# A change to a kernel

A Trainium2 kernel in raw Bass. Each change is traced through the code before it is run; then its result is given, and at the end why.

## The inputs

From the reference program:

~~~python
kernel_name = 'mk_gnn_preln_d4_gnn_r8_1f9471'
~~~

The reference program's inputs, by name, type and shape:

~~~text
x: float32 [6250, 128]
src: int32 [100000]
dst: int32 [100000]
edge_attr_128: float32 [100000, 128]
edge_attr_4: float32 [100000, 4]
edge_type_16: int32 [100000]
edge_type_3: int32 [100000]
L0_gnn_W_edge: float32 [4, 128, 128]
L0_gnn_b_edge: float32 [4, 128]
L0_gnn_W_ih: float32 [384, 128]
L0_gnn_W_hh: float32 [384, 128]
L0_gnn_b_ih: float32 [384]
L0_gnn_b_hh: float32 [384]
L1_gnn_u: float32 [16, 1]
L1_gnn_W1: float32 [513, 512]
L1_gnn_b1: float32 [512]
L1_gnn_W2: float32 [512, 128]
L1_gnn_b2: float32 [128]
L2_gnn_q_w1: float32 [128, 768]
L2_gnn_q_b1: float32 [768]
L2_gnn_q_w2: float32 [768, 128]
L2_gnn_q_b2: float32 [128]
L2_gnn_c1_wrel: float32 [3, 128, 768]
L2_gnn_c1_wroot: float32 [128, 768]
L2_gnn_c1_b: float32 [768]
L2_gnn_c2_wrel: float32 [3, 768, 128]
L2_gnn_c2_wroot: float32 [768, 128]
L2_gnn_c2_b: float32 [128]
L2_gnn_lin_w: float32 [128, 128]
L2_gnn_lin_b: float32 [128]
L3_gnn_W1: float32 [16, 4, 32, 32]
L3_gnn_root1: float32 [128, 128]
L3_gnn_bias1: float32 [128]
L3_gnn_W2: float32 [16, 4, 32, 32]
L3_gnn_root2: float32 [128, 128]
L3_gnn_bias2: float32 [128]
~~~

## The kernel

This version passes the check below. Parts that the changes do not touch are left out, as marked.

~~~python
import math
from contextlib import ExitStack
import concourse.bass as bass
from concourse import mybir
F32 = mybir.dt.float32
I32 = mybir.dt.int32
U8 = mybir.dt.uint8
BF16 = mybir.dt.bfloat16
ALU = mybir.AluOpType
ACT = mybir.ActivationFunctionType
P = 128
D = 128
N = 6250
E = 100000
BLOCKS = math.ceil(N / P)
LAST = N - (BLOCKS - 1) * P
PAIR = 2 * P
STEPS = math.ceil(N / PAIR)
NB = 2 * STEPS
NP = NB * P
J = 16
GROUPS = math.ceil(E / (P * J))
TAIL = (E - (GROUPS - 1) * P * J) // J
EC = GROUPS * J
# ... lines 25 to 36 stand in the diff
RT = T16 + T3
H1, H2 = 512, 768
C1, C2 = H1 // P, H2 // P
SRC_BITS, LO_BITS = 13, 8
LO_AT, E4_AT, E3_AT, E16_AT = 13, 21, 23, 25
class Count:
    def __init__(self, sem, unit=1):
        self.sem, self.unit, self.base = sem, unit, 0
    def at(self, n):
        return n * self.unit + self.base
    def done(self, n):
        self.base += n * self.unit
def stepped(eng, total, unroll, step, peel=1):
    turns = total // unroll - peel
# ... lines 51 to 57 left out
def cut(i, n):
    return slice(i, i + n) if isinstance(i, int) else bass.ds(i, n)
def first(i, n):
    return isinstance(i, int) and i < n
def build(nc, a, out):
    ctx = ExitStack()
    sems = {}
    def sem(name, unit=1):
        if name not in sems:
            sems[name] = Count(ctx.enter_context(nc.semaphore(name)), unit)
        return sems[name]
    names = {}
    def sb(name, shape, dt=F32, to=None):
        names[name] = names.get(name, 0) + 1
        name += f"_{names[name]}" if names[name] > 1 else ""
        return (to or ctx).enter_context(nc.sbuf_tensor(name, shape, dt))
    ds = bass.ds
    with ctx:
        edge_list = nc.dram_tensor("edge_list", [SLOTS, 1], I32, kind="Internal").ap()
        attr_rows = nc.dram_tensor("attr_rows", [SLOTS, ROW], F32, kind="Internal").ap()
# ... lines 78 to 82 left out
        hT = sb("hT", [P, NP])
        big = sb("big", [P, 3 * NP])
        sumT = big[:, 0:NP]
# ... lines 86 to 92 stand in the diff
        block_dst = sb("block_dst", [1, T], I32)
        block_src = sb("block_src", [1, T], I32)
        attr_count = sb("attr_count", [P, NB])
        rel_inv = sb("rel_inv", [P, NB, RT])
        iota = sb("iota", [P, T3 * P])
        ident = sb("ident", [P, P])
        ones = sb("ones", [P, P])
        mean_w = sb("mean_w", [P, P])
        pidx = sb("pidx", [P, 1])
        eps = sb("eps", [P, 1])
        ps = ctx.enter_context(nc.psum_tensor("ps", [P, 8, 512], F32))
        def grouped(ap, width=1):
# ... lines 105 to 113 left out
        bufs = {}
# ... lines 115 to 120 left out
        def norm_pe(pe, add=False):
# ... lines 122 to 145 left out
            def step(i, s):
                act.wait_ge(n_dev.sem, n_dev.at(i + 1))
                if not first(i, 2):
                    act.wait_ge(n_var.sem, n_var.at(i - 1))
                act.activation(bufs["sq"][:, s, :], bufs["dev"][:, s, :], ACT.Square).then_inc(n_sq.sem, 1)
                if not first(i, 1):
                    deviation(i - 1, 1 - s)
            stepped(act, STEPS, 2, step, peel=2)
            deviation(STEPS - 1, (STEPS - 1) % 2)
        def norm_dve(v, add=False):
            def output(j, s):
# ... lines 157 to 159 left out
                v.scalar_tensor_tensor(hT[:, col(j)], bufs["dev"][:, s, :], 0.0, bufs["sd"][:, s, :],
                                       ALU.max, ALU.mult).then_inc(n_out.sem, 1)
# ... lines 162 to 174 left out
        def norm_over(add=False):
# ... lines 176 to 180 left out
        def table_pe(pe, i, s, w, width):
# ... lines 182 to 184 left out
            for j in range(2):
                h = bufs["h"][:, s, j * P:(j + 1) * P]
                if w is None:
                    last = pe.transpose(ps[:, 4 + 2 * s + j, 0:P], h, ident[:])
                else:
                    last = nc.tensor.matmul(ps[:, 4 + 2 * s + j, 0:width], lhsT=h, rhs=w, start=True, stop=True)
            last.then_inc(t_mm.sem, 1)
        def table_dve(v, i, s, bias, width):
            v.wait_ge(t_mm.sem, t_mm.at(i + 1))
            if not first(i, 2):
                v.wait_ge(t_dma[s].sem, (i - s) * 8 + t_dma[s].base)
            for j in range(2):
                to, rows = bufs["rows"][:, s, j, :], ps[:, 4 + 2 * s + j, 0:width]
                last = v.tensor_copy(to, rows) if bias is None else v.tensor_tensor(to, rows, bias, ALU.add)
            last.then_inc(t_ev.sem, 1)
        def table_store(eng, i, s, table, width):
            eng.wait_ge(t_ev.sem, t_ev.at(i + 1))
            eng.dma_start(table.rearrange("(b p r) d -> p b (r d)", p=P, r=width // D)[:, cut(2 * i, 2), :],
                          bufs["rows"][:, s, :, :]).then_inc(t_dma[s].sem, 16)
        def table_stored(eng):
            for s in range(2):
                eng.wait_ge(t_dma[s].sem, t_dma[s].at((STEPS + 1 - s) // 2))
# ... lines 207 to 211 left out
        def table_rows(v, chain, at, mask, r):
            chain(v.tensor_scalar(idx[:], words[:], (1 << SRC_BITS) - 1, None, ALU.bitwise_and))
            if r > 1:
                chain(v.tensor_scalar(tmp_i1[:], words[:], at, mask, ALU.logical_shift_right, ALU.bitwise_and))
                chain(v.scalar_tensor_tensor(idx[:], idx[:], float(r), tmp_i1[:], ALU.mult, ALU.add))
        done_chain = [0]
        l0 = ctx.enter_context(ExitStack())
        type3 = sb("type3", [P, T], F32, l0)
        type16 = sb("type16", [P, T], F32, l0)
        gate_w = sb("gate_w", [P, 10, P], F32, l0)
        edge_w = gate_w[:, 6:10, :].rearrange("p t o -> p (t o)")
        edge_bias = sb("edge_bias", [P, T4 * D], F32, l0)
# ... lines 224 to 229 stand in the diff
            with ExitStack() as ph2:
                dst_i = sb("dst_i", [P, EC], I32, ph2)
                src_i = sb("src_i", [P, EC], I32, ph2)
                word = sb("word", [P, EC], I32, ph2)
                tmp_i = sb("tmp_i", [P, EC], I32, ph2)
                tmp2_i = sb("tmp2_i", [P, EC], I32, ph2)
                addr_dst = sb("addr_dst", [P, EC], I32, ph2)
# ... lines 237 to 261 left out
                s_after, s_blk, s_addr = sem("after"), sem("blk"), sem("addr")
                s_copy, s_scat, s_go = sem("addr_copy"), [sem("scat0"), sem("scat1")], sem("pool_go")
                s_rank, s_base = sem("ranked"), sem("base")
                with nc.Block() as block:
# ... lines 266 to 283 left out
                    def _(g):
# ... lines 285 to 303 left out
                        g.affine_select(out=ident[:], in_=ident[:], compare_op=ALU.not_equal, fill=1.0,
                                        base=0, pattern=[[-1, P]], channel_multiplier=1).then_inc(c, 1)
                        g.affine_select(out=strict[:], in_=strict[:], compare_op=ALU.is_gt, fill=0.0,
                                        base=0, pattern=[[1, P]], channel_multiplier=-1).then_inc(c, 1)
# ... lines 308 to 442 left out
            with nc.Block() as block:
# ... lines 444 to 499 left out
                def _(act):
                    def x_copy(b, s):
                        act.wait_ge(s_tp.sem, b + 1)
                        act.activation(xT[:, cut(b * P, P)], ps[:, s, 0:P], ACT.Copy).then_inc(s_tpc.sem, 1)
                    stepped(act, NB, 2, x_copy)
                    for k in range(10):
                        act.wait_ge(s_tp.sem, NB + k + 1)
                        act.activation(gate_w[:, k, :], ps[:, k % 2, 0:P], ACT.Copy).then_inc(s_tpc.sem, 1)
                    norm_act(act)
                    def stage(i, s):
                        if not first(i, 2):
                            act.wait_ge(t_mm.sem, t_mm.at(i - 1))
                        act.activation(bufs["h"][:, s, :], hT[:, col(i)], ACT.Copy).then_inc(h_ready.sem, 1)
# ... lines 513 to 519 left out
                def _(pe):
                    pe.wait_ge(s_x.sem, 32)
                    def x_transpose(b, s):
                        if not first(b, 2):
                            pe.wait_ge(s_tpc.sem, b - 1)
                        pe.transpose(ps[:, s, 0:P], x_stage[:, s, :], ident[:]).then_inc(s_tp.sem, 1)
# ... lines 526 to 530 left out
                    for k in range(10):
                        pe.wait_ge(s_tpc.sem, NB + k - 1)
                        pe.transpose(ps[:, k % 2, 0:P], w_nat[:, k, :], ident[:]).then_inc(s_tp.sem, 1)
# ... lines 534 to 538 left out
                def _(v):
                    v.memset(x_nat[:, (BLOCKS - 1) * D:NB * D], 0.0).then_inc(s_fill.sem, 1)
                    v.memset(pad_rows, 0.0).then_inc(s_unpack.sem, 1)
                    v.wait_ge(s_unpack.sem, 1)
                    v.memset(pad_rows.rearrange("p (t w) -> p t w", w=ROW)[:, :, D + 1:D + 2], float(NONE)).then_inc(s_fill.sem, 1)
                    v.memset(rows_now[:, :, :, D:D + 1].rearrange("p s j o -> p (s j) o"), 1.0).then_inc(s_fill.sem, 1)
                    v.wait_ge(s_x.sem, 32)
                    def x_to_stage(b, s):
                        if not first(b, 2):
                            v.wait_ge(s_tp.sem, b - 1)
                        v.tensor_copy(x_stage[:, s, :], x_nat[:, cut(b * D, D)]).then_inc(s_xs.sem, 1)
# ... lines 550 to 555 left out
                    n = [0]
                    def chain(ins):
                        n[0] += 1
# ... lines 559 to 564 stand in the diff
                                         (type16[:], E16_AT, 15)):
                        chain(v.tensor_scalar(tmp_i1[:], words[:], at, mask, ALU.logical_shift_right, ALU.bitwise_and))
                        chain(v.tensor_copy(to, tmp_i1[:]))
# ... lines 568 to 571 left out
            table_over()
            s_chain.done(done_chain[0])
        s_idx, s_got = sem("index_copied"), [sem(f"got{k}", 16) for k in range(U)]
# ... lines 575 to 592 stand in the diff
                        bufs["msg"][:, s, :], None, table,
# ... lines 594 to 630 stand in the diff
                with nc.Block() as block:
# ... lines 632 to 817 stand in the diff
            with ExitStack() as own:
                table_bufs(own, T4 * D)
                rz = sb("rz", [P, 2, 2 * PAIR], F32, own)
# ... lines 821 to 824 left out
                with nc.Block() as block:
                    @block.tensor
                    def _(pe):
                        def step(i, s):
                            a_, h_ = sumT[:, col(i)], hT[:, col(i)]
# ... lines 830 to 845 left out
                    def _(act):
                        def copy(j, s):
                            act.wait_ge(h_ready.sem, h_ready.at(j + 1))
                            act.activation(hT[:, col(j)], h_now[:, s, :], ACT.Copy).then_inc(r_cp.sem, 1)
                        def step(i, s):
# ... lines 851 to 853 left out
                            for k in range(2):
                                last = act.activation(rz[:, s, k * PAIR:(k + 1) * PAIR], ps[:, s, k * PAIR:(k + 1) * PAIR],
                                                      ACT.Sigmoid, bias=b_rz[:, k:k + 1])
                            last.then_inc(r_rz.sem, 1)
# ... lines 858 to 860 left out
                            act.activation(nn[:, s, :], t2[:, s, :], ACT.Tanh, bias=b_ih[:, 2:3]).then_inc(r_n.sem, 1)
# ... lines 862 to 864 left out
                    def _(v):
                        def step(i, s):
                            r, z = rz[:, s, 0:PAIR], rz[:, s, PAIR:2 * PAIR]
                            v.wait_ge(r_rz.sem, r_rz.at(i + 1))
                            v.scalar_tensor_tensor(t1[:, s, :], ps[:, 2 + s, PAIR:2 * PAIR], b_hh[:, 2:3], r,
                                                   ALU.add, ALU.mult).then_inc(r_t1.sem, 1)
# ... lines 871 to 875 left out
                            v.tensor_tensor(t1[:, s, :], hT[:, col(i)], nn[:, s, :], ALU.subtract).then_inc(r_d.sem, 1)
                            v.wait_ge(r_d.sem, r_d.at(i + 1))
                            v.tensor_tensor(t2[:, s, :], z, t1[:, s, :], ALU.mult).then_inc(r_e.sem, 1)
# ... lines 879 to 888 left out
                    def _(sp):
                        if table:
                            stepped(sp, STEPS, 2, lambda i, s: table_store(sp, i, s, table4, T4 * D))
                            table_stored(sp)
            for c in (r_mm, r_rz, r_t1, r_t2, r_n, r_d, r_e, r_cp):
                c.done(STEPS)
            if table:
                table_over()
            else:
                h_ready.done(STEPS)
        s_init = sem("init")
        for part in range(4):
            with ExitStack() as own:
                gather_bufs(own)
                agg_bufs(own)
# ... lines 904 to 951 stand in the diff
        c_th, c_mm, c_add = sem("c_types"), sem("c_mm"), sem("c_add")
        k_oh, k_tp, k_cp, k_mm, k_w, k_inv = sem("k_oh"), sem("k_tp"), sem("k_cp"), sem("k_mm"), sem("k_w"), sem("k_inv")
        with ExitStack() as own:
            oh = sb("rel_oh", [P, 2, P], F32, own)
            ohT = sb("rel_ohT", [P, 2, P], F32, own)
            th = sb("rel_th", [P, 2, RT], F32, own)
            junk = sb("rel_junk", [P, 2, T16], F32, own)
            rel = rel_inv[:].rearrange("p b r -> p (b r)")
            with nc.Block() as block:
                @block.tensor
                def _(pe):
# ... lines 963 to 976 left out
                    def look(i, s):
# ... lines 978 to 980 left out
                        pe.transpose(ps[:, 2 + s % 2, 0:P], oh[:, s % 2, :], ident[:]).then_inc(k_tp.sem, 1)
# ... lines 982 to 987 left out
                def _(act):
                    def copy(i, s):
                        act.wait_ge(k_tp.sem, k_tp.at(i + 1))
                        if not first(i, 2):
                            act.wait_ge(k_mm.sem, k_mm.at(i - 1))
                        act.activation(ohT[:, s % 2, :], ps[:, 2 + s % 2, 0:P], ACT.Copy).then_inc(k_cp.sem, 1)
                    stepped(act, T, 4, copy)
                @block.vector
                def _(v):
# ... lines 997 to 1019 left out
                    def weigh(j, s):
# ... lines 1021 to 1023 left out
                        v.scalar_tensor_tensor(junk[:, 0, :], iota[:, 0:T16], type16[:, cut(j, 1)],
                                               ps[:, 4 + s % 2, 0:T16], ALU.is_equal, ALU.mult,
                                               accum_out=w16[:, cut(j, 1)])
                        v.scalar_tensor_tensor(junk[:, 1, 0:T3], iota[:, 0:T3], type3[:, cut(j, 1)],
                                               ps[:, 4 + s % 2, T16:RT], ALU.is_equal, ALU.mult,
                                               accum_out=w3[:, cut(j, 1)]).then_inc(k_w.sem, 1)
# ... lines 1030 to 1044 left out
                    def _(pe):
                        norm_pe(pe, add)
                    @block.scalar
                    def _(act):
                        norm_act(act)
                    @block.vector
                    def _(v):
                        norm_dve(v, add)
# ... lines 1053 to 1106 left out
                def _(g):
                    g.wait_ge(e_w.sem, 96)
                    g.partition_broadcast(u0[:], u0[0:1, :], P).then_inc(e_b.sem, 1)
# ... lines 1110 to 1225 left out
                    def step(i, s):
                        hidden_pe(pe, i, C2, lambda n, c: qw1[:, c * P:(c + 1) * P], [hT[:, col(i)]])
                        if not first(i, 1):
                            output(i - 1, 1 - s)
                        if not first(i, 2):
                            table_pe(pe, i - 2, s, None, D)
# ... lines 1232 to 1246 left out
                    def step(i, s):
                        hidden_act(act, i, s, C2, hid, v3[:, 0, :])
                        if not first(i, 2):
                            output(i - 2, s)
# ... lines 1251 to 1278 left out
                def _(sp):
                    stepped(sp, STEPS, 2, lambda i, s: table_store(sp, i, s, table3, T3 * D))
                    table_stored(sp)
# ... lines 1282 to 1298 left out
                    def step(i, s):
                        hidden_pe(pe, i, C2, lambda n, c: c1w[:, n, c * P:(c + 1) * P],
                                  [rel_sums[:, cut(2 * i, 2), r, :] for r in range(T3)] + [hT[:, col(i)]])
                        if not first(i, 1):
                            output(i - 1, 1 - s)
# ... lines 1304 to 1349 left out
                def _(sp):
                    sp.dma_start(lin[:], a["L2_gnn_lin_w"]).then_inc(y_w.sem, 16)
                    columns(sp, lin_b[:], a["L2_gnn_lin_b"], 1, y_w.sem)
                @block.scalar
                def _(act):
                    def step(i, s):
                        act.wait_ge(y_a.sem, i + 1)
                        if not first(i, 2):
                            act.wait_ge(y_mm.sem, i - 1)
                        act.activation(rl[:, s, :], st[:, s, :], ACT.Relu).then_inc(y_r.sem, 1)
                    stepped(act, STEPS, 2, step)
# ... lines 1361 to 1363 left out
                    def step(i, s):
                        pe.wait_ge(y_r.sem, i + 1)
                        if not first(i, 2):
                            pe.wait_ge(y_x.sem, i - 1)
                        nc.tensor.matmul(ps[:, s, 0:PAIR], lhsT=lin[:], rhs=rl[:, s, :], start=True, stop=True)\
                            .then_inc(y_mm.sem, 1)
# ... lines 1370 to 1377 left out
                    def step(i, s):
                        if not first(i, 2):
                            v.wait_ge(y_r.sem, i - 1)
                        v.tensor_tensor(st[:, s, :], sumT[:, col(i)], hT[:, col(i)], ALU.add).then_inc(y_a.sem, 1)
                        if not first(i, 1):
                            output(i - 1, 1 - s)
# ... lines 1384 to 1439 left out
                        def step(i, s):
                            if not first(i, 2):
                                act.wait_ge(z_mm.sem, z_mm.at(i - 1))
                            act.activation(hs[:, s, :], hT[:, cut(i * P, P)], ACT.Copy).then_inc(z_h.sem, 1)
                            if not first(i, 1):
                                evacuate(i - 1, 1 - s)
# ... lines 1446 to 1476 left out
                def _(pe):
                    def step(i, s):
                        if not first(i, 2):
                            pe.wait_ge(r4_a.sem, r4_a.at(i - 1))
                        nc.tensor.matmul(ps[:, s, 0:PAIR], lhsT=root_w[:, 0, :], rhs=hT[:, col(i)], start=True, stop=True)\
                            .then_inc(r4_mm.sem, 1)
                    stepped(pe, STEPS, 2, step)
                @block.vector
                def _(v):
                    def step(i, s):
                        v.wait_ge(r4_mm.sem, r4_mm.at(i + 1))
                        if not first(i, 2):
                            v.wait_ge(r4_h.sem, r4_h.at(i - 1))
                        v.tensor_tensor(st[:, s, :], sumT[:, col(i)], ps[:, s, 0:PAIR], ALU.add).then_inc(r4_a.sem, 1)
                    stepped(v, STEPS, 2, step)
                @block.scalar
                def _(act):
                    def step(i, s):
                        act.wait_ge(r4_a.sem, r4_a.at(i + 1))
                        act.activation(hT[:, col(i)], st[:, s, :], ACT.Relu, bias=root_b[:, 0:1]).then_inc(r4_h.sem, 1)
                    stepped(act, STEPS, 2, step)
# ... lines 1498 to 1540 left out
                    def step(i, s):
                        act.wait_ge(o_tp.sem, i + 1)
                        if not first(i, 2):
                            act.wait_ge(o_dma[s].sem, (i - s) * 8)
                        act.activation(nat[:, s, :, :].rearrange("p k d -> p (k d)"), ps[:, 2 + s, 0:PAIR], ACT.Copy)\
                            .then_inc(o_cp.sem, 1)
# ... lines 1547 to 1574 left out
~~~

## The check

Each version is built for the chip and then run in the instruction-level simulator with its race detector on. The run must end, and the outputs must be finite and agree with the reference within bounds. A version can fail by a data race, a semaphore race, a deadlock, NaN or inf, wrong values, a read of memory that it has not written, or a refusal by the build. The simulator fills memory that was never written with NaN and refuses most reads of bytes that still belong to an earlier tile.

## Change 1, to the kernel above

~~~diff
--- before.py
+++ after.py
@@ -25,12 +25,16 @@
 T = 16 * math.ceil((math.ceil(E / P) + BLOCKS - 1) / 16)
 U = 16
 PADT = 52
-AHEAD = 2
+G = 4
+TURN = U // G
+GROUPS_T = T // G
+AHEAD = G
 SLOTS = P * T
 NONE = P
 ROW = D + 2
 HALF = 8
 BIG = 2.0 ** 126
+HUGE = 2.0 ** 119
 FMAX = 3.4028234663852886e38
 EPS = 1e-5
 T4, T3, T16 = 4, 3, 16
@@ -86,7 +90,8 @@
         attr_sumT = big[:, NP:2 * NP]
         attr_max = big[:, 2 * NP:3 * NP]
         words = sb("words", [P, T], I32)
-        idx = sb("idx", [P, T], I32)
+        idx_all = sb("idx", [P, T + HALF], I32)
+        idx = idx_all[:, 0:T]
         node = sb("node", [P, T + AHEAD])
         w3 = sb("w3", [P, T + AHEAD])
         w16 = sb("w16", [P, T + AHEAD])
@@ -224,6 +229,9 @@
         b_ih = sb("b_ih", [P, 3], F32, l0)
         b_hh = sb("b_hh", [P, 3], F32, l0)
         b_rz = sb("b_rz", [P, 2], F32, l0)
+        ones_b = sb("ones_b", [P, P], BF16, l0)
+        ident_row = sb("ident_row", [P, P], F32, l0)
+        edge_diag = sb("edge_diag", [P, P], BF16, l0)
         with ExitStack() as ph:
             addr_src = sb("addr_src", [P, EC], I32, ph)
             lo_src = sb("lo_src", [P, EC], F32, ph)
@@ -559,6 +567,10 @@
                         ins.then_inc(s_chain.sem, 1)
                         v.wait_ge(s_chain.sem, s_chain.at(n[0]))
                     v.memset(node[:, T:T + AHEAD], float(NONE))
+                    v.memset(idx_all[:, T:T + HALF], 0)
+                    v.memset(ones_b[:], 1.0)
+                    v.tensor_scalar(ident_row[:], ident[:], float(P), None, ALU.mult)
+                    v.tensor_scalar(edge_diag[:], ident[:], pidx[:, 0:1], None, ALU.mult)
                     v.memset(w3[:, T:T + AHEAD], 0.0)
                     v.memset(w16[:, T:T + AHEAD], 0.0)
                     for to, at, mask in ((node[:, 0:T], LO_AT, (1 << LO_BITS) - 1), (type3[:], E3_AT, 3),
@@ -575,18 +587,13 @@
         g_oh, g_mm, g_add = sem("one_hot"), sem("summed"), sem("added")
         def gather_bufs(to, width=P):
             bufs["msg"] = sb("msg", [P, U, D], F32, to)
-            bufs["oh"] = sb("oh", [P, 4, width], F32, to)
+            bufs["oh"] = sb("oh", [P, 2 * G, width], F32, to)
             bufs["idx_now"] = sb("idx_now", [P, 2, HALF], I32, to)
         def gather_pool(g, table):
             def turn(c, _):
                 for s in range(U):
                     h = s // HALF
                     if s % HALF == 0:
-                        if not first(c, 1):
-                            g.wait_ge(g_mm.sem, g_mm.at(c * U + (s + HALF - U)))
-                            g.sem_inc(s_go.sem, 1)
-                        g.tensor_copy(bufs["idx_now"][:, h, :], idx[:, cut(c * U + s, HALF)])\
-                            .then_inc(s_idx.sem, 1)
                         g.wait_ge(s_idx.sem, s_idx.at(c * 2 + (h + 1)))
                         g.sem_inc(s_go.sem, 1)
                     g.indirect_dma_start(
@@ -594,37 +601,59 @@
                         bass.IndirectOffsetOnAxis(ap=bufs["idx_now"][:, h, s % HALF:s % HALF + 1], axis=0))\
                         .then_inc(s_got[s].sem, 16)
             stepped(g, T // U, 1, turn)
-        def gather_pe(pe, c, s, width=P):
-            i = c * U + s
-            pe.wait_ge(g_oh.sem, g_oh.at(i + 1))
-            pe.wait_ge(s_got[s].sem, s_got[s].at(c + 1))
-            if not first(i, 2):
-                pe.wait_ge(g_add.sem, g_add.at(i - 1))
-            nc.tensor.matmul(ps[:, s % 2, 0:width], lhsT=bufs["msg"][:, s, :], rhs=bufs["oh"][:, s % 4, :],
-                             start=True, stop=True).then_inc(g_mm.sem, 1)
-        def one_hot(v, i, s, code, weight, width):
+        def gather_act(act, g, q):
+            if q % 2:
+                return
+            if q >= 0 and not first(g, 1):
+                act.wait_ge(g_mm.sem, g_mm.at(g))
+            act.activation(bufs["idx_now"][:, (q // 2 + 1) % 2, :], idx_all[:, cut((g + 2) * G, HALF)], ACT.Copy)\
+                .then_inc(s_idx.sem, 1)
+        def gather_pe(pe, g, q, width=P):
+            pe.wait_ge(g_oh.sem, g_oh.at(g + 1))
+            if not first(g, 2):
+                pe.wait_ge(g_add.sem, g_add.at((g - 1) * G))
+            for k in range(G):
+                got = s_got[q * G + k]
+                pe.wait_ge(got.sem, (g - q) * (16 // TURN) + got.at(1))
+                last = nc.tensor.matmul(sum_of(q, k, width), lhsT=bufs["msg"][:, q * G + k, :],
+                                        rhs=bufs["oh"][:, (q % 2) * G + k, :], start=True, stop=True)
+            last.then_inc(g_mm.sem, 1)
+        def sum_of(q, k, width):
+            if width * G <= 512:
+                return ps[:, q % 2, k * width:(k + 1) * width]
+            return ps[:, (q % 2) * G + k, 0:width]
+        def one_hot(v, g, q, code, weight, width):
+            if not first(g, 2):
+                v.wait_ge(g_mm.sem, g_mm.at(g - 1))
             if weight is None:
-                ins = v.tensor_scalar(bufs["oh"][:, s % 4, :], iota[:, 0:width], code[:, cut(i, 1)], None, ALU.is_equal)
-            else:
-                ins = v.tensor_scalar(bufs["oh"][:, s % 4, :], iota[:, 0:width], code[:, cut(i, 1)],
-                                      weight[:, cut(i, 1)], ALU.is_equal, ALU.mult)
-            ins.then_inc(g_oh.sem, 1)
-        def gather_dve(v, c, s, code, weight, width, to):
-            i = c * U + s
-            b = v.value_load(block_dst[0:1, cut(i, 1)], min_val=0, max_val=BLOCKS - 1)
-            one_hot(v, i + AHEAD, s + AHEAD, code, weight, width)
-            v.wait_ge(g_mm.sem, g_mm.at(i + 1))
-            if not first(i, 1):
-                v.wait_ge(g_add.sem, g_add.at(i))
-            at = to[:, ds(b * width, width)]
-            v.tensor_tensor(at, ps[:, s % 2, 0:width], at, ALU.add).then_inc(g_add.sem, 1)
+                v.tensor_tensor(bufs["oh"][:, (q % 2) * G:(q % 2 + 1) * G, :],
+                                iota[:, 0:width].unsqueeze(1).to_broadcast([P, G, width]),
+                                code[:, cut(g * G, G)].unsqueeze(2).to_broadcast([P, G, width]), ALU.is_equal)\
+                    .then_inc(g_oh.sem, 1)
+                return
+            for k in range(G):
+                last = v.tensor_scalar(bufs["oh"][:, (q % 2) * G + k, :], iota[:, 0:width], code[:, cut(g * G + k, 1)],
+                                       weight[:, cut(g * G + k, 1)], ALU.is_equal, ALU.mult)
+            last.then_inc(g_oh.sem, 1)
+        def add_sums(v, g, q, width, to):
+            for k in range(G):
+                i = g * G + k
+                b = v.value_load(block_dst[0:1, cut(i, 1)], min_val=0, max_val=BLOCKS - 1)
+                if k == 0:
+                    v.wait_ge(g_mm.sem, g_mm.at(g + 1))
+                if not first(i, 1):
+                    v.wait_ge(g_add.sem, g_add.at(i))
+                at = to[:, ds(b * width, width)]
+                v.tensor_tensor(at, sum_of(q, k, width), at, ALU.add).then_inc(g_add.sem, 1)
         def gather_over():
-            g_oh.done(T + AHEAD)
-            g_mm.done(T)
+            g_oh.done(GROUPS_T + 1)
+            g_mm.done(GROUPS_T)
             g_add.done(T)
-            s_idx.done(2 * T // U)
+            s_idx.done(GROUPS_T // 2 + 1)
             for k in range(U):
                 s_got[k].done(T // U)
+        def turns(eng, step, peel=1):
+            stepped(eng, GROUPS_T, TURN, step, peel)
         def gather_pass(table, code, weight, width=P, to=sumT):
             with ExitStack() as own:
                 gather_bufs(own, width)
@@ -632,186 +661,171 @@
                     @block.gpsimd
                     def _(g):
                         gather_pool(g, table)
+                    @block.scalar
+                    def _(act):
+                        gather_act(act, -2, -2)
+                        turns(act, lambda g, q: gather_act(act, g, q))
                     @block.tensor
                     def _(pe):
-                        stepped(pe, T // U, 1, lambda c, _: [gather_pe(pe, c, s, width) for s in range(U)])
+                        turns(pe, lambda g, q: gather_pe(pe, g, q, width))
                     @block.vector
                     def _(v):
                         v.memset(to[:, 0:NB * width], 0.0)
-                        for i in range(AHEAD):
-                            one_hot(v, i, i, code, weight, width)
-                        stepped(v, T // U, 1,
-                                lambda c, _: [gather_dve(v, c, s, code, weight, width, to) for s in range(U)])
+                        one_hot(v, 0, 0, code, weight, width)
+                        def step(g, q):
+                            one_hot(v, g + 1, q + 1, code, weight, width)
+                            add_sums(v, g, q, width, to)
+                        turns(v, step)
             gather_over()
-        AU = T // 4
-        a_ld = [sem(f"attr_rows{k}", 16) for k in range(4)]
-        a_oh, a_key, a_dg, a_k, a_s = sem("a_oh"), sem("a_key"), sem("a_diag"), sem("a_keys"), sem("a_sums")
-        a_rk, a_pm, a_x, a_sum = sem("a_rank"), sem("a_perm"), sem("a_sorted"), sem("a_added")
-        a_ls, a_eq, a_lim, a_c, a_v = sem("a_node_row"), sem("a_same"), sem("a_limit"), sem("a_ends"), sem("a_last")
-        a_lo, a_sc, a_t, a_st, a_m = sem("a_last_oh"), sem("a_scan"), sem("a_back"), sem("a_back_sb"), sem("a_picked")
-        a_b, a_mx = sem("a_absent"), sem("a_max")
-        agg_sems = (a_oh, a_key, a_dg, a_k, a_s, a_rk, a_pm, a_x, a_sum, a_ls, a_eq, a_lim, a_c, a_v, a_lo,
-                    a_sc, a_t, a_st, a_m, a_b, a_mx)
+        AU = GROUPS_T
+        FLUSH = 11
+        a_ld = [sem(f"attr_rows{k}", 16) for k in range(8)]
+        a_dve, a_act, a_pe, a_self = sem("a_dve"), sem("a_act"), sem("a_pe"), sem("a_dve_own")
+        KEY, SUM, CNT, PICK = 0, P, 2 * P, 2 * P + 1
+        FEAT, NODES, ENDS, BACK = 0, P, 2 * P + 1, 2 * P + 3
         def agg_bufs(to):
-            bufs["ar"] = sb("ar", [P, 4, ROW], F32, to)
+            bufs["ar"] = sb("ar", [P, 8, ROW], F32, to)
+            bufs["cols"] = sb("cols", [P, 8, 4], F32, to)
+            bufs["node1"] = sb("node1", [P, 8, 1], BF16, to)
             bufs["aoh"] = sb("aoh", [P, 2, P], F32, to)
-            bufs["cols"] = sb("cols", [P, 4, 4], F32, to)
-            bufs["diag"] = sb("diag", [P, 2, P], F32, to)
-            bufs["lob"] = sb("lob", [P, 2, P], F32, to)
+            bufs["diag"] = sb("diag", [P, 2, P], BF16, to)
+            bufs["perm"] = sb("perm", [P, 4, P], F32, to)
+            bufs["permb"] = sb("permb", [P, 2, P + 2], BF16, to)
+            bufs["lob"] = sb("lob", [P, 2, P], BF16, to)
+            bufs["sorted"] = sb("sorted", [P, 2, 2 * P + 3], F32, to)
+            bufs["fall"] = sb("fall", [P, P], F32, to)
+            bufs["scan"] = sb("scan", [P, 2, P], F32, to)
+            bufs["last"] = sb("last", [P, 4, P], F32, to)
+            bufs["back"] = sb("back", [P, 2, P + 1], F32, to)
+            bufs["absent"] = sb("absent", [P, 1], F32, to)
             bufs["junk"] = sb("junk", [P, P], F32, to)
-            bufs["perm"] = sb("perm", [P, 2, P + 1], F32, to)
-            bufs["ls"] = sb("ls", [P, P + 1], F32, to)
-            bufs["eq"] = sb("eq", [P, P], F32, to)
-            bufs["lim"] = sb("lim", [P, P], F32, to)
-            bufs["nbig"] = sb("nbig", [P, 1], F32, to)
-            bufs["ends"] = sb("ends", [P, 4], F32, to)
-            bufs["last"] = sb("last", [P, 2, P], F32, to)
-            bufs["scan"] = sb("scan", [P, 2, P], F32, to)
-            bufs["back"] = sb("back", [P, P + 1], F32, to)
-            bufs["absent"] = sb("absent", [P, 1], F32, to)
         def known(u, stage):
             return not isinstance(u, int) or 0 <= u - stage < AU
         def agg_sp(sp, part, u, s):
-            if not first(u, 4):
-                sp.wait_ge(a_x.sem, a_x.at(u - 3))
-                sp.wait_ge(a_s.sem, a_s.at(u - 3))
-                sp.wait_ge(a_dg.sem, a_dg.at(u - 3))
+            if not first(u, 8):
+                sp.wait_ge(a_pe.sem, a_pe.at(u - 2))
             rows_v = attr_rows.rearrange("(p t) w -> p (t w)", p=P)
             sp.dma_start(bufs["ar"][:, s, :], rows_v[:, cut((u + part * AU) * ROW, ROW)]).then_inc(a_ld[s].sem, 16)
+        def signal(eng, last, step):
+            if last is None:
+                eng.sem_inc(step.sem, 1)
+            else:
+                last.then_inc(step.sem, 1)
         def agg_act(act, u, s):
-            cols, ar = bufs["cols"], bufs["ar"]
-            if known(u, 0):
-                act.wait_ge(a_key.sem, a_key.at(u + 1))
-                if not first(u, 2):
-                    act.wait_ge(a_x.sem, a_x.at(u - 1))
-                act.activation(bufs["diag"][:, s % 2, :], ident[:], ACT.Copy, scale=cols[:, s, 0:1])
-                act.activation(bufs["lob"][:, s % 2, :], ones[:], ACT.Copy, scale=ar[:, s, D + 1:D + 2])\
-                    .then_inc(a_dg.sem, 1)
+            cols, ar, last = bufs["cols"], bufs["ar"], None
+            def at(stage, n):
+                return (s - stage) % n
+            if not first(u, 1):
+                act.wait_ge(a_dve.sem, a_dve.at(u))
+                act.wait_ge(a_pe.sem, a_pe.at(u))
+            if known(u, 6):
+                last = act.activation(bufs["sorted"][:, at(6, 2), :], ps[:, 4 + at(1, 2), 0:2 * P + 3], ACT.Copy)
+            if known(u, 9):
+                last = act.activation(bufs["back"][:, at(9, 2), 0:P], ps[:, 4 + at(1, 2), BACK:BACK + P], ACT.Copy)
+            if known(u, 4):
+                last = act.activation(bufs["permb"][:, at(4, 2), 1:P + 1], bufs["perm"][:, at(4, 4), :], ACT.Copy)
+                last = act.activation(bufs["lob"][:, at(4, 2), :], ones[:], ACT.Copy, scale=cols[:, at(4, 8), 2:3])
+            if known(u, 1):
+                last = act.activation(bufs["diag"][:, at(1, 2), :], ident_row[:], ACT.Copy, scale=ar[:, at(1, 8), D + 1:D + 2])
+            signal(act, last, a_act)
+        def agg_pe(pe, u, s):
+            ar, mm = bufs["ar"], nc.tensor.matmul
+            dve_bank, act_bank = ps[:, 2 + s % 2, :], ps[:, 4 + s % 2, :]
+            last = None
+            def at(stage, n):
+                return (s - stage) % n
+            if not first(u, 1):
+                pe.wait_ge(a_dve.sem, a_dve.at(u))
+                pe.wait_ge(a_act.sem, a_act.at(u))
             if known(u, 2):
-                k = u - 2
-                act.wait_ge(a_x.sem, a_x.at(k + 1))
-                if not first(k, 1):
-                    act.wait_ge(a_eq.sem, a_eq.at(k))
-                act.activation(bufs["ls"][:, 1:P + 1], ps[:, 4, P:2 * P], ACT.Copy).then_inc(a_ls.sem, 1)
-                act.wait_ge(a_eq.sem, a_eq.at(k + 1))
-                if not first(k, 1):
-                    act.wait_ge(a_sc.sem, a_sc.at(k))
-                act.activation(bufs["lim"][:], bufs["eq"][:], ACT.Identity, bias=bufs["nbig"][:, 0:1], scale=2 * BIG)\
-                    .then_inc(a_lim.sem, 1)
-            if known(u, 3):
-                m = u - 3
-                act.wait_ge(a_t.sem, a_t.at(m + 1))
-                if not first(m, 1):
-                    act.wait_ge(a_m.sem, a_m.at(m))
-                act.activation(bufs["back"][:, 0:P], ps[:, 5, 0:P], ACT.Copy).then_inc(a_st.sem, 1)
-        def agg_pe(pe, u, s):
-            cols, ar = bufs["cols"], bufs["ar"]
-            mm = nc.tensor.matmul
-            if known(u, 3):
-                m = u - 3
-                pe.wait_ge(a_sc.sem, a_sc.at(m + 1))
-                if not first(m, 1):
-                    pe.wait_ge(a_st.sem, a_st.at(m))
-                pe.transpose(ps[:, 5, 0:P], bufs["scan"][:, (s + 1) % 2, :], ident[:]).then_inc(a_t.sem, 1)
-            if known(u, 0):
-                pe.wait_ge(a_dg.sem, a_dg.at(u + 1))
-                if not first(u, 1):
-                    pe.wait_ge(a_rk.sem, a_rk.at(u))
-                mm(ps[:, 3, 0:P], lhsT=ones[:], rhs=bufs["diag"][:, s % 2, :], start=True, stop=True)\
-                    .then_inc(a_k.sem, 1)
-                pe.wait_ge(a_oh.sem, a_oh.at(u + 1))
-                if not first(u, 1):
-                    pe.wait_ge(a_sum.sem, a_sum.at(u))
-                mm(ps[:, 2, 0:P], lhsT=ar[:, s, 0:D], rhs=bufs["aoh"][:, s % 2, :], start=True, stop=True)
-                mm(ps[:, 2, P:P + 1], lhsT=bufs["aoh"][:, s % 2, :], rhs=ones[:, 0:1], start=True, stop=True)\
-                    .then_inc(a_s.sem, 1)
-            if known(u, 1):
-                j, t = u - 1, (s + 3) % 4
-                perm = bufs["perm"][:, t % 2, :]
-                pe.wait_ge(a_pm.sem, a_pm.at(j + 1))
-                if not first(j, 1):
-                    pe.wait_ge(a_sc.sem, a_sc.at(j))
-                mm(ps[:, 4, 0:P], lhsT=ar[:, t, 0:D], rhs=perm[:, 0:P], start=True, stop=True)
-                mm(ps[:, 4, P:2 * P], lhsT=bufs["lob"][:, t % 2, :], rhs=perm[:, 0:P], start=True, stop=True)
-                mm(ps[:, 4, 2 * P:2 * P + 1], lhsT=perm[:, 0:P], rhs=cols[:, t, 1:2], start=True, stop=True)
-                mm(ps[:, 4, 2 * P + 1:2 * P + 2], lhsT=perm[:, 1:P + 1], rhs=cols[:, t, 1:2], start=True, stop=True)\
-                    .then_inc(a_x.sem, 1)
-            if known(u, 3):
-                m = u - 3
-                pe.wait_ge(a_st.sem, a_st.at(m + 1))
-                if not first(m, 1):
-                    pe.wait_ge(a_mx.sem, a_mx.at(m))
-                mm(ps[:, 6, 0:P + 1], lhsT=bufs["last"][:, (s + 1) % 2, :], rhs=bufs["back"][:, 0:P + 1],
-                   start=True, stop=True).then_inc(a_m.sem, 1)
+                mm(dve_bank[:, KEY:KEY + P], lhsT=ones_b[:], rhs=bufs["diag"][:, at(2, 2), :], start=True, stop=False)
+                mm(dve_bank[:, KEY:KEY + P], lhsT=ones_b[:], rhs=edge_diag[:], start=False, stop=True)
+                one = bufs["aoh"][:, at(2, 2), :]
+                mm(dve_bank[:, SUM:SUM + P], lhsT=ar[:, at(2, 8), 0:D], rhs=one, start=True, stop=True)
+                last = mm(dve_bank[:, CNT:CNT + 1], lhsT=one, rhs=ones[:, 0:1], start=True, stop=True)
+            if known(u, 5):
+                permb, node1 = bufs["permb"][:, at(5, 2), :], bufs["node1"][:, at(5, 8), :]
+                mm(act_bank[:, FEAT:FEAT + P], lhsT=ar[:, at(5, 8), 0:D], rhs=bufs["perm"][:, at(5, 4), :],
+                   start=True, stop=True)
+                mm(act_bank[:, NODES:NODES + P + 1], lhsT=bufs["lob"][:, at(5, 2), :], rhs=permb[:, 0:P + 1],
+                   start=True, stop=True)
+                mm(act_bank[:, ENDS:ENDS + 1], lhsT=permb[:, 1:P + 1], rhs=node1, start=True, stop=True)
+                last = mm(act_bank[:, ENDS + 1:ENDS + 2], lhsT=permb[:, 2:P + 2], rhs=node1, start=True, stop=True)
+            if known(u, 8):
+                last = pe.transpose(act_bank[:, BACK:BACK + P], bufs["scan"][:, at(8, 2), :], ident[:])
+            if known(u, 10):
+                last = mm(dve_bank[:, PICK:PICK + P + 1], lhsT=bufs["last"][:, at(10, 4), :],
+                          rhs=bufs["back"][:, at(10, 2), :], start=True, stop=True)
+            signal(pe, last, a_pe)
         def agg_dve(v, part, u, s):
             cols, ar = bufs["cols"], bufs["ar"]
+            bank = ps[:, 2 + (s - 1) % 2, :]
+            def at(stage, n):
+                return (s - stage) % n
             def block_of(t):
                 return v.value_load(block_src[0:1, cut(t + part * AU, 1)], min_val=0, max_val=BLOCKS - 1)
+            if not first(u, 1):
+                v.wait_ge(a_dve.sem, a_dve.at(u))
+                v.wait_ge(a_pe.sem, a_pe.at(u))
+                v.wait_ge(a_act.sem, a_act.at(u))
+            if known(u, 3):
+                v.tensor_scalar(bufs["junk"][:], bank[:, KEY:KEY + P], cols[:, at(3, 8), 0:1], None, ALU.is_lt, ALU.add,
+                                accum_out=cols[:, at(3, 8), 1:2]).then_inc(a_self.sem, 1)
+            if known(u, 7):
+                x = bufs["sorted"][:, at(7, 2), :]
+                v.tensor_tensor(bufs["fall"][:], x[:, NODES:NODES + P], x[:, NODES + 1:NODES + P + 1], ALU.subtract)\
+                    .then_inc(a_self.sem, 1)
+                v.scalar_tensor_tensor(cols[:, at(7, 8), 3:4], x[:, ENDS:ENDS + 1], x[:, ENDS + 1:ENDS + 2],
+                                       x[:, ENDS:ENDS + 1], ALU.not_equal, ALU.mult)
+            if known(u, 11):
+                b = block_of(u - 11)
+                v.tensor_scalar(bufs["absent"][:], bank[:, PICK + P:PICK + P + 1], -1.0, FMAX, ALU.add, ALU.mult)\
+                    .then_inc(a_self.sem, 1)
+            if known(u, 0):
+                v.wait_ge(a_ld[s].sem, a_ld[s].at(1) + (u - s) * 2)
+                v.scalar_tensor_tensor(cols[:, s, 0:1], ar[:, s, D + 1:D + 2], float(P), pidx[:], ALU.mult, ALU.add)
+                v.tensor_scalar(cols[:, s, 2:3], ar[:, s, D + 1:D + 2], 1.0, HUGE, ALU.add, ALU.mult)
+                last = v.tensor_scalar(bufs["node1"][:, s, :], ar[:, s, D + 1:D + 2], 1.0, None, ALU.add)
             if known(u, 1):
-                j, t = u - 1, (s + 3) % 4
-                v.wait_ge(a_k.sem, a_k.at(j + 1))
-                v.tensor_scalar(bufs["junk"][:], ps[:, 3, 0:P], cols[:, t, 0:1], None, ALU.is_lt, ALU.add,
-                                accum_out=cols[:, t, 2:3]).then_inc(a_rk.sem, 1)
-                v.wait_ge(a_rk.sem, a_rk.at(j + 1))
-                if not first(j, 2):
-                    v.wait_ge(a_x.sem, a_x.at(j - 1))
-                v.tensor_scalar(bufs["perm"][:, t % 2, 0:P], iota[:, 0:P], cols[:, t, 2:3], None, ALU.is_equal)\
-                    .then_inc(a_pm.sem, 1)
-            if known(u, 0):
-                v.wait_ge(a_ld[s].sem, a_ld[s].at(1) + (u - s) * 4)
-                if not first(u, 2):
-                    v.wait_ge(a_s.sem, a_s.at(u - 1))
-                v.tensor_scalar(bufs["aoh"][:, s % 2, :], iota[:, 0:P], ar[:, s, D + 1:D + 2], None, ALU.is_equal)\
-                    .then_inc(a_oh.sem, 1)
-                v.tensor_scalar(cols[:, s, 1:2], ar[:, s, D + 1:D + 2], 1.0, None, ALU.add)
-                v.scalar_tensor_tensor(cols[:, s, 0:1], ar[:, s, D + 1:D + 2], float(P), pidx[:], ALU.mult, ALU.add)\
-                    .then_inc(a_key.sem, 1)
-            if known(u, 1):
-                b = block_of(j)
-                v.wait_ge(a_s.sem, a_s.at(j + 1))
-                if not first(j, 1):
-                    v.wait_ge(a_sum.sem, a_sum.at(j))
-                at = attr_sumT[:, ds(b * P, P)]
-                v.tensor_tensor(at, ps[:, 2, 0:P], at, ALU.add)
-                at = attr_count[:, ds(b, 1)]
-                v.tensor_tensor(at, ps[:, 2, P:P + 1], at, ALU.add).then_inc(a_sum.sem, 1)
-            if known(u, 2):
-                k = u - 2
-                v.wait_ge(a_ls.sem, a_ls.at(k + 1))
-                if not first(k, 1):
-                    v.wait_ge(a_lim.sem, a_lim.at(k))
-                v.tensor_tensor(bufs["eq"][:], bufs["ls"][:, 1:P + 1], bufs["ls"][:, 0:P], ALU.is_equal)\
-                    .then_inc(a_eq.sem, 1)
-                v.tensor_copy(bufs["ends"][:, 0:2], ps[:, 4, 2 * P:2 * P + 2]).then_inc(a_c.sem, 1)
-                v.wait_ge(a_c.sem, a_c.at(k + 1))
-                v.scalar_tensor_tensor(bufs["ends"][:, 2:3], bufs["ends"][:, 0:1], bufs["ends"][:, 1:2],
-                                       bufs["ends"][:, 0:1], ALU.not_equal, ALU.mult).then_inc(a_v.sem, 1)
-                v.wait_ge(a_v.sem, a_v.at(k + 1))
-                if not first(k, 2):
-                    v.wait_ge(a_m.sem, a_m.at(k - 1))
-                v.tensor_scalar(bufs["last"][:, s % 2, :], iota[:, 0:P], 1.0, bufs["ends"][:, 2:3],
-                                ALU.add, ALU.is_equal).then_inc(a_lo.sem, 1)
-                v.wait_ge(a_lim.sem, a_lim.at(k + 1))
-                if not first(k, 2):
-                    v.wait_ge(a_t.sem, a_t.at(k - 1))
-                v.tensor_tensor_scan(bufs["scan"][:, s % 2, :], bufs["lim"][:], ps[:, 4, 0:P], -BIG, ALU.min, ALU.max)\
-                    .then_inc(a_sc.sem, 1)
+                last = v.tensor_scalar(bufs["aoh"][:, at(1, 2), :], iota[:, 0:P], ar[:, at(1, 8), D + 1:D + 2], None, ALU.is_equal)
+            own = a_own(u)
             if known(u, 3):
-                m = u - 3
-                b = block_of(m)
-                v.wait_ge(a_m.sem, a_m.at(m + 1))
-                v.tensor_scalar(bufs["absent"][:], ps[:, 6, P:P + 1], -1.0, FMAX, ALU.add, ALU.mult).then_inc(a_b.sem, 1)
-                v.wait_ge(a_b.sem, a_b.at(m + 1))
-                if not first(m, 1):
-                    v.wait_ge(a_mx.sem, a_mx.at(m))
-                at = attr_max[:, ds(b * P, P)]
-                v.scalar_tensor_tensor(at, ps[:, 6, 0:P], bufs["absent"][:, 0:1], at, ALU.add, ALU.max)\
-                    .then_inc(a_mx.sem, 1)
+                v.wait_ge(a_self.sem, own(1))
+                last = v.tensor_scalar(bufs["perm"][:, at(3, 4), :], iota[:, 0:P], cols[:, at(3, 8), 1:2], None, ALU.is_equal)
+            if known(u, 7):
+                v.wait_ge(a_self.sem, own(2))
+                last = v.tensor_tensor_scan(bufs["scan"][:, at(7, 2), :], bufs["fall"][:], x[:, FEAT:FEAT + P], -BIG, ALU.add, ALU.max)
+            if known(u, 8):
+                last = v.tensor_scalar(bufs["last"][:, at(8, 4), :], iota[:, 0:P], 1.0, cols[:, at(8, 8), 3:4],
+                                ALU.add, ALU.is_equal)
+            if known(u, 11):
+                v.wait_ge(a_self.sem, own(3))
+                to = attr_max[:, ds(b * P, P)]
+                last = v.scalar_tensor_tensor(to, bank[:, PICK:PICK + P], bufs["absent"][:, 0:1], to, ALU.add, ALU.max)
+            if known(u, 3):
+                b = block_of(u - 3)
+                to = attr_sumT[:, ds(b * P, P)]
+                v.tensor_tensor(to, bank[:, SUM:SUM + P], to, ALU.add)
+                to = attr_count[:, ds(b, 1)]
+                last = v.tensor_tensor(to, bank[:, CNT:CNT + 1], to, ALU.add)
+            signal(v, last, a_dve)
+        def a_own(u):
+            def before(stage):
+                return u - stage if not isinstance(u, int) else min(max(u - stage, 0), AU)
+            def own(k):
+                total = a_self.base
+                for n, stage in enumerate((3, 7, 11)):
+                    total = before(stage) + total
+                    if n < k and known(u, stage):
+                        total = total + 1
+                return total
+            return own
         def agg_over():
-            for c in agg_sems:
-                c.done(AU)
+            for c in (a_dve, a_act, a_pe):
+                c.done(AU + FLUSH)
+            a_self.done(3 * AU)
             for c in a_ld:
-                c.done(AU // 4)
+                c.done(AU // 8)
         r_mm, r_rz, r_t1, r_t2 = sem("r_mm"), sem("r_rz"), sem("r_t1"), sem("r_t2")
         r_n, r_d, r_e, r_cp = sem("r_n"), sem("r_d"), sem("r_e"), sem("r_cp")
         def gru(table):
@@ -904,48 +918,51 @@
                 with nc.Block() as block:
                     @block.sync
                     def _(sp):
-                        stepped(sp, T // U, 1, lambda c, _: [agg_sp(sp, part, c * 4 + s, s) for s in range(4)])
+                        stepped(sp, AU, 8, lambda u, s: agg_sp(sp, part, u, s))
                     @block.gpsimd
                     def _(g):
                         gather_pool(g, table4)
                     @block.scalar
                     def _(act):
+                        gather_act(act, -2, -2)
                         act.wait_ge(s_init.sem, part + 1)
-                        stepped(act, T // U, 1, lambda c, _: [agg_act(act, c * 4 + s, s) for s in range(4)])
-                        for s in range(3):
-                            agg_act(act, AU + s, s)
+                        def step(u, s):
+                            if known(u, 0):
+                                gather_act(act, u, s)
+                            agg_act(act, u, s)
+                        stepped(act, AU, 8, step, peel=2)
+                        for s in range(FLUSH):
+                            step(AU + s, s)
                     @block.tensor
                     def _(pe):
-                        def turn(c, _):
-                            for s in range(U):
-                                gather_pe(pe, c, s)
-                                if s % 4 == 3:
-                                    agg_pe(pe, c * 4 + s // 4, s // 4)
-                        stepped(pe, T // U, 1, turn)
-                        for s in range(3):
-                            agg_pe(pe, AU + s, s)
+                        def step(u, s):
+                            if known(u, 0):
+                                gather_pe(pe, u, s % TURN)
+                            agg_pe(pe, u, s)
+                        stepped(pe, AU, 8, step, peel=2)
+                        for s in range(FLUSH):
+                            step(AU + s, s)
                     @block.vector
                     def _(v):
-                        v.memset(bufs["perm"][:, :, P:P + 1].rearrange("p s o -> p (s o)"), 0.0)
-                        v.memset(bufs["ls"][:, 0:1], -1.0)
-                        v.memset(bufs["nbig"][:], -BIG)
-                        v.memset(bufs["back"][:, P:P + 1], 1.0)
+                        v.memset(bufs["permb"][:, :, 0:1].rearrange("p s o -> p (s o)"), 0.0)
+                        v.memset(bufs["permb"][:, :, P + 1:P + 2].rearrange("p s o -> p (s o)"), 0.0)
+                        v.memset(bufs["back"][:, :, P:P + 1].rearrange("p s o -> p (s o)"), 1.0)
                         if part == 0:
                             v.memset(attr_count[:], 0.0)
                             v.memset(attr_sumT, 0.0)
                             v.memset(attr_max, -FMAX)
                         v.memset(sumT, 0.0).then_inc(s_init.sem, 1)
                         v.wait_ge(s_init.sem, part + 1)
-                        for i in range(AHEAD):
-                            one_hot(v, i, i, node, None, P)
-                        def turn(c, _):
-                            for s in range(U):
-                                gather_dve(v, c, s, node, None, P, sumT)
-                                if s % 4 == 3:
-                                    agg_dve(v, part, c * 4 + s // 4, s // 4)
-                        stepped(v, T // U, 1, turn)
-                        for s in range(3):
-                            agg_dve(v, part, AU + s, s)
+                        one_hot(v, 0, 0, node, None, P)
+                        def step(u, s):
+                            if known(u, 0):
+                                one_hot(v, u + 1, s + 1, node, None, P)
+                            agg_dve(v, part, u, s)
+                            if known(u, 0):
+                                add_sums(v, u, s, P, sumT)
+                        stepped(v, AU, 8, step, peel=2)
+                        for s in range(FLUSH):
+                            step(AU + s, s)
             gather_over()
             agg_over()
             gru(part < 3)
~~~

### Trace

1. Hunks in order.
- Constants: G=4, TURN=4, AHEAD=4, HUGE. With T=832, GROUPS_T=AU=208.
- `idx` becomes a view of `idx_all` [P, 840].
- New `ones_b`, `ident_row`, `edge_diag`, filled in the unpack block.
- Gather: index copies move from Pool to ACT; `oh` grows to 8 slots; matmuls are signalled per group of 4; sums go to banks 0-1, or 0-7 when wide.
- Aggregation: 21 semaphores become `a_dve`, `a_act`, `a_pe`, `a_self`; PSUM banks 2-5; eleven flush steps.
- Driver: unroll 8, peel 2, then `step(AU + s, s)` for s=0..10.

2. Can Pool overwrite `msg`, or ACT `idx_now`, early? `gather_act(-2,-2)` fills slot 0 from columns 0:8 and g=0 fills slot 1 from 8:16. At g=2 it waits g_mm>=2 and refills slot 0 from 16:24. Pool turn c=1, h=0 waits s_idx>=3, which is that refill, so groups 0 and 1 have been multiplied and msg slots 0-7 are free. At g=206 the slice is 832:840, filled by `v.memset(idx_all[:, T:T + HALF], 0)`. Increments are 1+104=105, matching `GROUPS_T // 2 + 1`. Indices stay below 2^24, so the ACT copy through fp32 is exact.

3. One-hots and sums. `one_hot` for g=2 rewrites half 0 and waits g_mm>=1, so group 0 has been read. The last one, g=208, reads node columns 832:836, inside T+4. It makes 209 increments, matching `done(GROUPS_T + 1)`. PE at g=2 waits g_add>=4, group 0's four adds, before rewriting bank 0; DVE reads the other bank meanwhile. For width 384, `sum_of` takes whole banks in two sets of four. The got wait is (g-q)*4+16, that is 16(c+1). These hold.

4. Which agg steps run together? ACT waits DVE and PE at u, PE waits DVE and ACT at u, and DVE waits all three. So all engines share one step number if each count means what it says. PE writes banks 2+s%2 and 4+s%2; DVE reads 2+(s-1)%2 and ACT reads 4+(s-1)%2. No bank is shared. Columns: KEY 0:128, SUM 128:256, CNT 256, PICK 257:386; FEAT 0:128, NODES 128:257, ENDS 257:259, BACK 259:387. All fit in 512. KEY's accumulating pair closes before SUM's start flag clears the bank's bits, so no partial sum is lost, as the Trainium skill's PSUM page describes the zero region.

5. Slot lifetimes. `perm` (4) is written at stage 3 and read at 4 and 5; `last` (4) at 8 and 10; `scan`, `back`, `diag`, `lob`, `permb`, `sorted` and `aoh` (2) are each read one stage later. `cols` has 8 slots: stage 8 reads column 3 while stage 0 writes columns 0 and 2 of that slot. `ar`: the load for u waits a_pe>=u-2, so PE step u-3, stage 5 of item u-8, is done. The ld wait is 16+(u-s)*2, which is right for 8 slots.

6. Values. Diag entries are 128*node, at most 16384 with an 8-bit significand, exact in bf16; edge numbers to 127 and node+1 to 129 are exact also. `lob` reaches 129*2^119, finite. `fall` is 0 inside a run and at most -2^119 at a change, so add-then-max restarts the scan. The start adds at most about -2^126 to -BIG, finite. Matmul operand pairs share a dtype, and the pad columns of `permb` and `back` are memset before `s_init`.

7. `a_self`: rank, fall and absent are incremented in that order. At u=20, own(1) is 17+13+9+1=40, the rank of this step. At u=218, own(3) is 208+208+207+1=624, equal to 3*AU. This holds.

8. Does each count still mean its step when a step is empty? `signal` does `eng.sem_inc(step.sem, 1)` when `last is None`. At the start, ACT u=0 and PE u=0,1 are empty, but no earlier engine increment of those semaphores is pending, so nothing can be overtaken.

At the end, ACT's last work is stage 9 at u=216: the copy of item 207 into `back`, whose completion should raise a_act from 216 to 217. At u=217 ACT waits only a_dve>=217 and a_pe>=217. Those come from DVE and PE step 216, neither of which waits for ACT's step 216. ACT then issues `sem_inc` on a_act. The skill's PSUM page says a sequencer increment waits for prior instructions to be dispatched, not completed. So a_act can reach 217 by this increment while the copy is still running.

9. Who relies on that value? PE at u=217 does `pe.wait_ge(a_act.sem, a_act.at(u))`, 217, then the PICK matmul reads `bufs["back"][:, at(10, 2), :]` for item 207, exactly what the copy writes. Two different increments can meet this wait. Nothing in ACT's u=217 waits on a_act itself, unlike DVE, which waits its own a_dve.

10. The same shape appears on PE. Its last matmul is u=217; at u=218 it waits a_dve and a_act>=218, neither dependent on that matmul, then increments a_pe. DVE at u=218 waits a_pe>=218 and reads PICK of item 207. DVE itself is never empty: stage 11 is known through u=218.

11. Remaining places. Deadlock: PE group u needs one_hot from DVE step u-1 and adds from u-2, and ACT's index copy from u-2 (u even) or u-3 (u odd), all earlier steps. Peel 2 makes sixteen integer steps, covering stage 11, if `stepped` peels the front; its body is left out. SBUF growth is small: `oh` in wide passes adds 6 KiB; the total cannot be formed with lines left out.

12. Weighing: the arithmetic, slots and PSUM banks close. What stays open is the drain, where the bare increment at u=217 on ACT, then at u=218 on PE, is not ordered behind the preceding engine increment. The forecast is a semaphore race first, in part 0's flush, with the stale read of `back` its companion. It depends on the simulator letting a bare increment pass work in flight, so a pass remains possible.

Verdict before the run: it fails with a semaphore race (chance of passing: 45 in 100).

### Result

The version failed with a semaphore race.

~~~text
SemaphoreRace: DVE (I-6770) waits for semaphore $178 a_act >= 217, which can be met by Activation (I-2647) (incremented it to 217) and also by Activation (I-2650) (incremented it to 218): on hardware the wait may pass after either.
~~~

## Trying a fix

Step 8 found it. DVE I-6770 is the `a_act` wait of u=217; I-2647 is likely ACT's copy of u=216, raising it to 217, and I-2650 the bare increment to 218. The repair orders every empty step's increment behind its predecessor, including PE's from step 10.

~~~diff
--- before.py
+++ after.py
@@ -707,6 +707,8 @@
             rows_v = attr_rows.rearrange("(p t) w -> p (t w)", p=P)
             sp.dma_start(bufs["ar"][:, s, :], rows_v[:, cut((u + part * AU) * ROW, ROW)]).then_inc(a_ld[s].sem, 16)
-        def signal(eng, last, step):
+        def signal(eng, last, step, u):
             if last is None:
+                if not first(u, 1):
+                    eng.wait_ge(step.sem, step.at(u))
                 eng.sem_inc(step.sem, 1)
             else:
@@ -728,5 +730,5 @@
             if known(u, 1):
                 last = act.activation(bufs["diag"][:, at(1, 2), :], ident_row[:], ACT.Copy, scale=ar[:, at(1, 8), D + 1:D + 2])
-            signal(act, last, a_act)
+            signal(act, last, a_act, u)
         def agg_pe(pe, u, s):
             ar, mm = bufs["ar"], nc.tensor.matmul
@@ -757,5 +759,5 @@
                 last = mm(dve_bank[:, PICK:PICK + P + 1], lhsT=bufs["last"][:, at(10, 4), :],
                           rhs=bufs["back"][:, at(10, 2), :], start=True, stop=True)
-            signal(pe, last, a_pe)
+            signal(pe, last, a_pe, u)
         def agg_dve(v, part, u, s):
             cols, ar = bufs["cols"], bufs["ar"]
@@ -809,5 +811,5 @@
                 to = attr_count[:, ds(b, 1)]
                 last = v.tensor_tensor(to, bank[:, CNT:CNT + 1], to, ALU.add)
-            signal(v, last, a_dve)
+            signal(v, last, a_dve, u)
         def a_own(u):
             def before(stage):
~~~

Each empty step after the first waits for its own count of finished steps, so its bare increment comes after every increment a peer's wait for that count includes. Totals stay AU + FLUSH. The new wait needs only earlier work of the same engine, so it adds no cycle. `a_self` and the gather counts recount correctly. The remaining risk is a fault hidden behind this one, in values or in the later gather passes. Chance of passing: 81 in 100.

The patched version passed the check.

The pass confirms that waiting on the engine's own count removes the reported race, and shows no hidden fault behind it; the patched version was not run on a chip. The patch cures the fault, and its new wait stands only in steps where the engine has no aggregation work. No run tested the PE side alone, and DVE's `signal` call never reaches the bare increment, since every DVE step has work.

## Why change 1 failed

The deciding rule is on the Trainium skill's PSUM page: a sequencer-only increment waits for earlier instructions to be dispatched, not completed. Before the change each aggregation semaphore was raised by `then_inc` on the instruction that did the work, so no bare increment existed on them. In part 0 the base of `a_act` is 0, so the counts 217 and 218 in the message belong to ACT's steps 216 and 217: the copy into `back` and the bare increment after it.

A chip could be harmed (not run): PE also waits `a_act` >= 217 and then reads `back` for item 207, possibly mid-copy.

The trace in hindsight. The forecast was right. Step 8 decided it, by asking what an empty step's count still means. Step 9 used PE's wait for the value; the message names DVE's wait for the same value, which step 4 had already set down. Steps 8 and 9 hold.

The result settles step 12's doubt whether the checker lets a bare increment pass an engine increment still pending. The PE twin of step 10 is not in the message; the patched version orders it through the same wait in `signal`. Step 11 rested on the unprinted body of `stepped` for the peeled trips, and it left the space total unformed; the patched version's pass settles both for the simulator.

To carry over. When per-stage semaphores are merged into one step counter per engine, list the steps where an engine has no work, the drain included, and check, for each wait that does not count a given bare `sem_inc`, that this increment is ordered either behind the completion of the increments that the wait counts, or behind the wait itself. The patch takes the first way.
